# A change to a kernel

A Trainium2 kernel in raw Bass. Each change is traced through the code before it is run; then its result is given, and at the end why.

## The inputs

From the reference program:

~~~python
kernel_name = 'mk_decoder_postln_d1_seqx_r2_c735e5'
~~~

The reference program's inputs, by name, type and shape:

~~~text
x: float32 [16, 224, 512]
ctx_1024: float32 [16, 750, 512]
L0_attn_Wq: float32 [32, 32]
L0_attn_Wk: float32 [32, 32]
L0_attn_Wv: float32 [32, 32]
L0_attn_Wu: float32 [512, 512]
L0_attn_bu: float32 [512]
L0_xattn_Wq: float32 [512, 512]
L0_xattn_bq: float32 [512]
L0_xattn_Wk: float32 [512, 512]
L0_xattn_bk: float32 [512]
L0_xattn_Wv: float32 [512, 512]
L0_xattn_bv: float32 [512]
L0_ffn_wf: float32 [512, 512]
L0_ffn_uf: float32 [512, 512]
L0_ffn_bf: float32 [512]
L0_ffn_wi: float32 [512, 512]
L0_ffn_ui: float32 [512, 512]
L0_ffn_bi: float32 [512]
L0_ffn_wc: float32 [512, 512]
L0_ffn_uc: float32 [512, 512]
L0_ffn_bc: float32 [512]
L0_ffn_wo: float32 [512, 512]
L0_ffn_uo: float32 [512, 512]
L0_ffn_bo: float32 [512]
L0_ffn_in_c: float32 [512]
~~~

## The kernel

This version passes the check below. Parts that the changes do not touch are left out, as marked.

~~~python
from contextlib import ExitStack
import numpy as np
import concourse.bass as bass
from concourse import mybir
F32 = mybir.dt.float32
F32R = mybir.dt.float32r
BF16 = mybir.dt.bfloat16
ALU = mybir.AluOpType
ACT = mybir.ActivationFunctionType
AX = mybir.AxisListType
B, T, D = 16, 224, 512
H, C = 16, 32
TC = 2
R = T // TC
# ... lines 15 to 18 left out
G = 4
NG = H // G
NEG = -1.0e30
EPS = 1e-5
def wait(eng, sem, value):
    if not (isinstance(value, int) and value <= 0):
        eng.wait_ge(sem, value)
def within(n, end):
    return not isinstance(n, int) or 0 <= n < end
def self_attention(nc, io, x1):
    with ExitStack() as ctx:
        def sb(name, shape, dt=F32):
            return ctx.enter_context(nc.sbuf_tensor("a_" + name, shape, dt))
        def sem(name):
            return ctx.enter_context(nc.semaphore("a_" + name))
        identity = sb("identity", [128, 128])
        identity_b = sb("identity_b", [R, R], BF16)
        mask = sb("mask", [R, G, R], BF16)
        wq3 = sb("wq3", [C, 3, C])
        wk3 = sb("wk3", [C, 3, C])
        a_f = sb("a_f", [3 * C, 3 * C])
        a_stack = sb("a_stack", [3 * C, 3 * C], F32R)
        wv_diag = sb("wv_diag", [128, 128])
        wu_raw = sb("wu_raw", [128, KC, D])
# ... lines 43 to 51 stand in the diff
        nmax = sb("nmax", [R, 2, TC, G])
        rsum = sb("rsum", [R, 2, TC, G])
        rinv = sb("rinv", [R, 2, TC, G])
        p0 = sb("p0", [R, 2, G, R])
        p1 = sb("p1", [R, 2, G, T])
        pt0_hi = sb("pt0_hi", [R, 2, G, T], F32R)
        pt0_lo = sb("pt0_lo", [R, 2, G, T], F32R)
        pt1_hi = sb("pt1_hi", [R, 2, G, R], F32R)
        pt1_lo = sb("pt1_lo", [R, 2, G, R], F32R)
        yt_hi = sb("yt_hi", [128, NG, T], F32R)
        yt_lo = sb("yt_lo", [128, NG, T], F32R)
        xres = sb("xres", [R, TC, D])
# ... lines 64 to 71 left out
        ps_s = ctx.enter_context(nc.psum_tensor("a_ps_s", [128, 3, 512], F32))
        ps_t = ctx.enter_context(nc.psum_tensor("a_ps_t", [128, 3, 512], F32))
        ps_y = ctx.enter_context(nc.psum_tensor("a_ps_y", [128, 2, 512], F32))
        const_ready = sem("const_ready")
        w_in = sem("w_in")
        diag_in = sem("diag_in")
        bu_in = sem("bu_in")
        prep_id = sem("prep_id")
# ... lines 80 to 87 stand in the diff
        vh_done = sem("vh_done")
        vl_done = sem("vl_done")
        z_done = sem("z_done")
        zh_done = sem("zh_done")
        zl_done = sem("zl_done")
        s_done = sem("s_done")
# ... lines 94 to 96 left out
        norm_done = sem("norm_done")
# ... lines 98 to 100 left out
        pv_done = sem("pv_done")
        yh_done = sem("yh_done")
        yl_done = sem("yl_done")
        wu_done = sem("wu_done")
        xb_done = sem("xb_done")
# ... lines 106 to 112 left out
        STEPS = B * NG
        block = ctx.enter_context(nc.Block())
        @block.sync
        def _(sp):
            for j in range(3):
                sp.dma_start(wq3[:, j, :], io["wq"]).then_inc(w_in, 16)
                sp.dma_start(wk3[:, j, :], io["wk"]).then_inc(w_in, 16)
            sp.dma_start(wu_raw[:], io["wu_t"].rearrange("(k p) e -> p k e", p=128)).then_inc(w_in, 16)
            sp.wait_ge(const_ready, 1)
            for g in range(G):
                sp.dma_start(wv_diag[C * g:C * g + C, C * g:C * g + C], io["wv"]).then_inc(diag_in, 16)
# ... lines 124 to 159 stand in the diff
            pe.wait_ge(const_ready, 5)
            pe.wait_ge(w_in, 7 * 16)
            pe.wait_ge(diag_in, 4 * 16)
            pe.matmul(ps_y[0:3 * C, 0, 0:3 * C], wq3[:, :, :], wk3[:, :, :], start=True, stop=True).then_inc(prep_mm, 1)
            for k in range(KC):
                if k >= 2:
                    pe.wait_ge(prep_dve, k)
                pe.matmul(ps_s[:, k % 2, :], wv_diag[:], wu_raw[:, k, :], start=True, stop=True).then_inc(prep_mm, 1)
            def z(n, g):
                if not within(n, STEPS):
                    return
# ... lines 171 to 178 stand in the diff
                    return
# ... lines 180 to 186 stand in the diff
                for half in range(2):
# ... lines 188 to 194 stand in the diff
            def t(n, g):
                if not within(n, STEPS):
                    return
                wait(pe, norm_done, 2 * (n + 1))
                for half in range(2):
                    wait(pe, ptl_done, 3 * (n - 1) + half + 1)
                    for h in (2 * half, 2 * half + 1):
                        at = (h % 2) * T
                        pe.transpose(ps_t[0:R, half, at:at + R], p0[:, g % 2, h, :], identity[0:R, 0:R])
                        mm = pe.transpose(ps_t[0:R, half, at + R:at + T], p1[:, g % 2, h, 0:R], identity[0:R, 0:R])
                    mm.then_inc(t_done, 1)
                wait(pe, ptl_done, 3 * n)
                for h in range(G):
                    mm = pe.transpose(ps_t[0:R, 2, h * R:h * R + R], p1[:, g % 2, h, R:T], identity[0:R, 0:R])
                mm.then_inc(t_done, 1)
            def pv(n, g, b):
                if not within(n, STEPS):
# ... lines 212 to 218 stand in the diff
                        wait(pe, r_done, TC * (b - 1) + half + 1)
                    terms = ((v_hi, pt0_hi, pt1_hi), (v_hi, pt0_lo, pt1_lo), (v_lo, pt0_hi, pt1_hi))
                    for i, (v, pt0, pt1) in enumerate(terms):
                        pe.matmul(ps_y[:, half, 0:2 * T], v[:, g % 2, 0, :], pt0[:, g % 2, 2 * half:2 * half + 2, :],
                                  start=(i == 0), stop=False, skip_group_check=True)
                        later = ps_y[:, half, 0:2 * T].rearrange("p (h t) -> p h t", h=2)[:, :, R:T]
                        mm = pe.matmul(later, v[:, g % 2, 1, :], pt1[:, g % 2, 2 * half:2 * half + 2, :],
                                       start=False, stop=(i == 2), skip_group_check=True)
                    mm.then_inc(pv_done, 1)
            def wu(b):
# ... lines 229 to 235 stand in the diff
                    for y, w in ((yt_hi, w_hi), (yt_hi, w_lo), (yt_lo, w_hi)):
                        for k in range(KC):
                            mm = pe.matmul(ps_y[0:R, c, :], y[:, k, c * R:c * R + R], w[:, k, :],
                                           start=(i == 0), stop=(i == 3 * KC - 1))
                            i += 1
                    mm.then_inc(wu_done, 1)
            pe.wait_ge(prep_dve, 1 + KC)
            z(0, 0)
            z(1, 1)
# ... lines 245 to 256 stand in the diff
                steps(b)
            steps(B - 1)
            steps(B)
        @block.scalar
        def _(act):
            act.wait_ge(prep_mm, 1)
            act.activation(a_f[:], ps_y[0:3 * C, 0, 0:3 * C], ACT.Copy, scale=float(D) ** -0.5).then_inc(prep_act, 1)
            act.wait_ge(prep_act, 1)
            act.activation(a_stack[:], a_f[:], ACT.Copy).then_inc(prep_act, 1)
            for k in range(KC):
                act.wait_ge(prep_mm, 2 + k)
                act.activation(w_hi[:, k, :], ps_s[:, k % 2, :], ACT.Copy).then_inc(prep_act, 1)
            def exp(n, g, banks):
                if not within(n, STEPS):
                    return
                wait(act, t_done, 3 * (n - 1))
                for bank in banks:
                    wait(act, max_done, 3 * n + bank + 1)
                    c = 0 if bank == 0 else 1
                    for h in range(G) if bank == 0 else (2 * bank - 2, 2 * bank - 1):
                        src = ps_s[0:R, 0, h * R:h * R + R] if c == 0 else ps_s[0:R, bank, (h % 2) * T:(h % 2) * T + T]
                        e = act.activation((p1 if c else p0)[:, g % 2, h, :], src, ACT.Exp, bias=nmax[:, g % 2, c, h:h + 1],
                                           accum_out=rsum[:, g % 2, c, h:h + 1])
                    e.then_inc(exp_done, 1)
            def pth(n, g):
                if not within(n, STEPS):
                    return
                wait(act, pv_done, 2 * (n - 1))
                for half in range(2):
                    wait(act, t_done, 3 * n + half + 1)
# ... lines 287 to 301 stand in the diff
                wait(act, s_done, 3 * (n - 1))
                for half in range(2):
                    wait(act, z_done, 2 * n + half + 1)
                    act.activation(zs[:, g % 2, 2 * half:2 * half + 2, :], ps_y[0:3 * C, half, 0:2 * T], ACT.Copy).then_inc(zh_done, 1)
            zh(0, 0)
            zh(1, 1)
# ... lines 308 to 319 stand in the diff
                steps(b)
            steps(B - 1)
            steps(B)
        @block.vector
        def _(dve):
            dve.wait_ge(prep_act, 2)
            dve.tensor_tensor(a_stack[2 * C:3 * C, :], a_f[2 * C:3 * C, :], a_stack[2 * C:3 * C, :], ALU.subtract).then_inc(prep_dve, 1)
            for k in range(KC):
                dve.wait_ge(prep_act, 3 + k)
                dve.tensor_tensor(w_lo[:, k, :], ps_s[:, k % 2, :], w_hi[:, k, :], ALU.subtract).then_inc(prep_dve, 1)
# ... lines 330 to 344 stand in the diff
                wait(dve, s_done, 3 * n + 1)
                dve.tensor_reduce(nmax[:, g % 2, 0, :], ps_s[0:R, 0, 0:G * R].rearrange("p (h t) -> p h t", h=G),
                                  AX.X, ALU.max, negate=True).then_inc(max_done, 1)
                for bank in (1, 2):
                    wait(dve, s_done, 3 * n + bank + 1)
                    dve.tensor_reduce(nmax[:, g % 2, 1, 2 * bank - 2:2 * bank], ps_s[0:R, bank, 0:2 * T].rearrange("p (h t) -> p h t", h=2),
                                      AX.X, ALU.max, negate=True).then_inc(max_done, 1)
            def inverse(n, g):
                if not within(n, STEPS):
                    return
                wait(dve, exp_done, 3 * (n + 1))
                wait(dve, norm_done, 2 * (n - 1))
                dve.reciprocal(rinv[:, g % 2, :, :], rsum[:, g % 2, :, :]).then_inc(rinv_done, 1)
            def ptl(n, g):
                if not within(n, STEPS):
                    return
                for half in range(2):
                    wait(dve, pth_done, 3 * n + half + 1)
                    part = slice(2 * half, 2 * half + 2)
                    dve.tensor_tensor(pt0_lo[:, g % 2, part, :], ps_t[0:R, half, 0:2 * T], pt0_hi[:, g % 2, part, :], ALU.subtract)                       .then_inc(ptl_done, 1)
                wait(dve, pth_done, 3 * (n + 1))
                dve.tensor_tensor(pt1_lo[:, g % 2, :, :], ps_t[0:R, 2, 0:G * R], pt1_hi[:, g % 2, :, :], ALU.subtract)                   .then_inc(ptl_done, 1)
            def yl(n, g, half):
                if not within(n, STEPS):
                    return
                wait(dve, yh_done, 2 * n + half + 1)
                for h in (2 * half, 2 * half + 1):
                    y = dve.tensor_tensor(yt_lo[C * h:C * h + C, g, :], ps_y[C * h:C * h + C, half, (h % 2) * T:(h % 2) * T + T],
                                          yt_hi[C * h:C * h + C, g, :], ALU.subtract)
                y.then_inc(yl_done, 1)
            def zl(n, g):
                if not within(n, STEPS):
                    return
                for half in range(2):
                    wait(dve, zh_done, 2 * n + half + 1)
                    low = zs[2 * C:3 * C, g % 2, 2 * half:2 * half + 2, :]
                    dve.tensor_tensor(low, ps_y[2 * C:3 * C, half, 0:2 * T], low, ALU.subtract).then_inc(zl_done, 1)
            def residual(b):
                if not within(b, B):
                    return
                wait(dve, xb_done, b + 1)
                for c in range(TC):
                    wait(dve, wu_done, TC * b + c + 1)
                    dve.tensor_tensor(r[:, c, :], ps_y[0:R, c, :], xb[:, c, :], ALU.add).then_inc(r_done, 1)
# ... lines 389 to 400 left out
            def norm(b):
                if not within(b, B):
                    return
                wait(dve, rstd_done, b + 1)
                wait(dve, stored, 16 * b)
                for c in range(TC):
                    dve.tensor_scalar(xn[:, c, :], r[:, c, :], mv[:, c, 0:1], rstd[:, c, :], ALU.subtract, ALU.mult)\
# ... lines 408 to 432 stand in the diff
                steps(b)
            steps(B - 1)
            steps(B)
        @block.gpsimd
        def _(pool):
            pool.memset(wv_diag[:], 0.0).then_inc(const_ready, 1)
# ... lines 439 to 444 left out
            pool.affine_select(out=mask[:], in_=mask[:], compare_op=ALU.is_ge, fill=NEG, base=0,
                               pattern=[[0, G], [-1, R]], channel_multiplier=1).then_inc(prep_id, 1)
            pool.wait_ge(prep_id, 2)
            pool.tensor_copy(identity_b[:], identity[0:R, 0:R]).then_inc(const_ready, 1)
            pool.wait_ge(bu_in, 16)
            def xl(n, g):
# ... lines 451 to 472 stand in the diff
            def residual_bias(b):
                if not within(b, B):
                    return
                wait(pool, res_in, 16 * (b + 1))
                wait(pool, r_done, TC * b)
                pool.tensor_tensor(xb[:], xres[:], bu_all[:, :].rearrange("p (a d) -> p a d", a=1).to_broadcast((R, TC, D)), ALU.add)\
                    .then_inc(xb_done, 1)
                wait(pool, xb_done, b + 1)
            def power(b):
                if not within(b, B):
                    return
                wait(pool, veps_done, b + 1)
                wait(pool, xn_done, TC * b)
                pool.tensor_tensor(rstd[:], veps[:], mhalf[:], ALU.pow).then_inc(rstd_done, 1)
# ... lines 487 to 500 stand in the diff
            steps(1)
            with pool.Fori(2, B - 1) as b:
                steps(b)
            steps(B - 1)
            steps(B)
def split_weights(nc, name, plan):
    with ExitStack() as ctx:
# ... lines 508 to 518 left out
        def _(act):
            for i, (_, hi, _) in enumerate(plan):
                act.wait_ge(landed[i % 2], 16 * (i // 2 + 1))
                act.activation(hi[:], raw[i % 2][:], ACT.Copy).then_inc(rounded, 1)
        @block.vector
        def _(dve):
            for i, (_, hi, lo) in enumerate(plan):
                dve.wait_ge(rounded, i + 1)
                dve.tensor_tensor(lo[:], raw[i % 2][:], hi[:], ALU.subtract).then_inc(split, 1)
def cross_attention(nc, io, x1, x2):
    with ExitStack() as ctx:
        def sb(name, shape, dt=F32):
            return ctx.enter_context(nc.sbuf_tensor("x_" + name, shape, dt))
        def sem(name):
            return ctx.enter_context(nc.semaphore("x_" + name))
# ... lines 534 to 543 left out
        split_weights(nc, "x_wv", [(io["xwv_t"], wv_hi, wv_lo)])
        weight_products(nc, io, identity, m_hi, m_lo, zbias, kbias, qk_bias, bv_all, mhalf)
# ... lines 546 to 576 left out
        ps_s = ctx.enter_context(nc.psum_tensor("x_ps_s", [128, 4, 512], F32))
# ... lines 578 to 594 left out
        s_done = sem("s_done")
# ... lines 596 to 620 left out
        def _(sp):
            def loads(b):
# ... lines 623 to 627 left out
                sp.dma_start(ct_raw[:], io["ct"][b].rearrange("(k p) t -> p k t", p=128)).then_inc(ct_in, 16)
                wait(sp, cxl_done, XC * b)
                sp.dma_start(cx_raw[:], io["cx"][b].rearrange("(c p) d -> p c d", p=XR)).then_inc(cx_in, 16)
            def store(b):
                sp.wait_ge(xn_done, TC * (b + 1))
                sp.dma_start(x2[b].rearrange("(c p) d -> p c d", p=R), xn[:]).then_inc(stored, 16)
            loads(0)
            loads(1)
            with sp.Fori(2, B) as b:
                loads(b)
                store(b - 2)
            store(B - 2)
            store(B - 1)
            sp.wait_ge(stored, 16 * B)
        @block.tensor
        def _(pe):
# ... lines 644 to 652 left out
            def p_turn(b):
                wait(pe, exp_done, TC * (b + 1))
                for j in range(XC):
                    for c in range(TC):
                        mm = pe.transpose(ps_s[0:XR, j // 2, (j % 2) * T + c * R:(j % 2) * T + c * R + R],
# ... lines 658 to 670 left out
            def ot(b):
                wait(pe, ptl_done, b + 1)
                wait(pe, cxl_done, XC * (b + 1))
                wait(pe, x1tl_done, min(b + 2, B) if isinstance(b, int) else b + 2)
# ... lines 675 to 682 left out
            def s(b):
# ... lines 684 to 686 left out
                for c in range(TC):
                    i = 0
                    for z, x in ((zt_hi, ct_hi), (zt_hi, ct_lo), (zt_lo, ct_hi)):
                        for k in range(KC):
                            for half in range(2):
                                mm = pe.matmul(ps_s[0:R, 2 * c + half, 0:XH + 1], z[:, k, c * R:c * R + R],
                                               x[:, k, half * XH:half * XH + XH + 1], start=(i == 0), stop=(i == 3 * KC - 1))
                            i += 1
                    mm.then_inc(s_done, 1)
            def out(b):
                wait(pe, otl_done, b + 1)
                wait(pe, ztl_done, min(b + 2, B) if isinstance(b, int) else b + 2)
# ... lines 699 to 720 left out
            with pe.Fori(1, B) as b:
# ... lines 722 to 724 left out
        def _(act):
            def x1th(b):
                wait(act, x1t_done, b + 1)
                wait(act, zt_done, b)
                act.activation(x1t_hi[:, 0:2, :], ps_g[:, 0, 0:2 * T], ACT.Copy)
                act.activation(x1t_hi[:, 2:4, :], ps_g[:, 1, 0:2 * T], ACT.Copy).then_inc(x1th_done, 1)
            def cth(b):
                wait(act, ct_in, 16 * (b + 1))
                wait(act, s_done, TC * b)
                for k in range(KC):
                    act.activation(ct_hi[:, k, 0:TX], ct_raw[:, k, :], ACT.Copy).then_inc(cth_done, 1)
            def pth(b):
                wait(act, pt_done, b + 1)
                wait(act, ot_done, b)
                for j in range(XC // 2):
                    a = act.activation(pt_hi[:, 2 * j:2 * j + 2, :], ps_s[0:XR, j, 0:2 * T], ACT.Copy)
                a.then_inc(pth_done, 1)
            def zth(b):
                wait(act, zt_done, b + 1)
                wait(act, s_done, TC * b)
# ... lines 745 to 747 left out
            def oth(b):
                wait(act, ot_done, b + 1)
                wait(act, out_done, b)
                act.activation(ot_hi[:, 0:2, :], ps_g[:, 0, 0:2 * T], ACT.Copy)
                act.activation(ot_hi[:, 2:4, :], ps_g[:, 1, 0:2 * T], ACT.Copy).then_inc(oth_done, 1)
            def cxh(b):
                wait(act, cx_in, 16 * (b + 1))
                wait(act, ot_done, b)
                for j in range(XC):
                    act.activation(cx_hi[:, j, :], cx_raw[:, j, :], ACT.Copy).then_inc(cxh_done, 1)
            def exp(b):
                wait(act, pt_done, b)
                wait(act, rinv_done, b)
                for c in range(TC):
                    wait(act, shift_done, TC * b + c + 1)
                    act.activation(p[:, c, :].rearrange("p (a t) -> p a t", a=2), ps_s[0:R, 2 * c:2 * c + 2, 0:XH],
                                   ACT.Exp, bias=shift[:, c:c + 1], accum_out=rsum[:, c:c + 1]).then_inc(exp_done, 1)
            def step(b):
# ... lines 766 to 774 left out
                if within(b, B):
                    cxh(b)
                    exp(b)
            step(0)
            with act.Fori(1, B) as b:
# ... lines 780 to 782 left out
        def _(dve):
            def x1tl(b):
                wait(dve, x1th_done, b + 1)
                dve.tensor_tensor(x1t_lo[:, 0:2, :], ps_g[:, 0, 0:2 * T], x1t_hi[:, 0:2, :], ALU.subtract)
                dve.tensor_tensor(x1t_lo[:, 2:4, :], ps_g[:, 1, 0:2 * T], x1t_hi[:, 2:4, :], ALU.subtract).then_inc(x1tl_done, 1)
# ... lines 788 to 795 left out
            def ptl(b):
                wait(dve, pth_done, b + 1)
                for j in range(XC // 2):
                    q = dve.tensor_tensor(pt_lo[:, 2 * j:2 * j + 2, :], ps_s[0:XR, j, 0:2 * T], pt_hi[:, 2 * j:2 * j + 2, :],
                                          ALU.subtract)
                q.then_inc(ptl_done, 1)
            def ztl(b):
                wait(dve, zth_done, b + 1)
                for k in range(KC):
                    q = dve.scalar_tensor_tensor(out=zt_lo[:, k, :], in0=pair(ps_h, k), scalar=zbias[:, k:k + 1],
                                                 in1=zt_hi[:, k, :], op0=ALU.add, op1=ALU.subtract)
                q.then_inc(ztl_done, 1)
            def otl(b):
                wait(dve, oth_done, b + 1)
                dve.tensor_tensor(ot_lo[:, 0:2, :], ps_g[:, 0, 0:2 * T], ot_hi[:, 0:2, :], ALU.subtract)
                dve.tensor_tensor(ot_lo[:, 2:4, :], ps_g[:, 1, 0:2 * T], ot_hi[:, 2:4, :], ALU.subtract).then_inc(otl_done, 1)
            def row_max(b):
                wait(dve, rowbias_done, b + 1)
                for c in range(TC):
                    wait(dve, s_done, TC * b + c + 1)
                    dve.tensor_reduce(smax[:, c:c + 1], ps_s[0:R, 2 * c:2 * c + 2, 0:XH], AX.XY, ALU.max).then_inc(max_done, 1)
# ... lines 817 to 820 left out
                    dve.tensor_tensor(shift[:, c:c + 1], rowbias[:, c:c + 1], biased_max[:, c:c + 1], ALU.subtract)\
# ... lines 822 to 837 left out
            def inverse(b):
                wait(dve, exp_done, TC * (b + 1))
                wait(dve, r_done, TC * b)
                dve.reciprocal(rinv[:], rsum[:]).then_inc(rinv_done, 1)
            def norm(b):
                wait(dve, rstd_done, b + 1)
                wait(dve, stored, 16 * b)
                for c in range(TC):
                    dve.tensor_scalar(xn[:, c, :], r[:, c, :], mv[:, c, 0:1], rstd[:, c, :], ALU.subtract, ALU.mult)\
                       .then_inc(xn_done, 1)
            def step(b):
# ... lines 849 to 851 left out
                if within(b - 1, B):
                    ptl(b - 1)
# ... lines 854 to 862 left out
                if within(b, B):
                    inverse(b)
            step(0)
            with dve.Fori(1, B) as b:
# ... lines 867 to 869 left out
        def _(pool):
            pool.memset(ct_hi[:, :, TX:TX + 2].bitcast(F32), 0.0).then_inc(pad_done, 1)
            pool.memset(ct_lo[:, :, TX:TX + 2].bitcast(F32), 0.0).then_inc(pad_done, 1)
            def step(b):
                if within(b, B):
                    for k in range(KC):
                        wait(pool, cth_done, KC * b + k + 1)
                        pool.tensor_tensor(ct_lo[:, k, 0:TX], ct_raw[:, k, :], ct_hi[:, k, 0:TX], ALU.subtract).then_inc(ctl_done, 1)
                    for j in range(XC):
                        wait(pool, cxh_done, XC * b + j + 1)
                        pool.tensor_tensor(cx_lo[:, j, :], cx_raw[:, j, :], cx_hi[:, j, :], ALU.subtract).then_inc(cxl_done, 1)
# ... lines 881 to 890 left out
            with pool.Fori(1, B) as b:
                step(b)
            step(B)
def weight_products(nc, io, identity, m_hi, m_lo, zbias, kbias, qk_bias, bv_all, mhalf):
    with ExitStack() as ctx:
# ... lines 896 to 910 left out
        def _(sp):
            sp.dma_start(wq[:], io["xwq"].rearrange("(k p) e -> p k e", p=128)).then_inc(w_in, 16)
            sp.dma_start(wk[:], io["xwk"].rearrange("(k p) e -> p k e", p=128)).then_inc(w_in, 16)
            sp.dma_start(bv_all[:], io["xbv"].rearrange("(a d) -> a d", a=1).to_broadcast((R, D))).then_inc(w_in, 16)
            with nc.allow_non_contiguous_dma(reason="biases by partition"):
                sp.dma_start(bq[:], io["xbq"].rearrange("(k p a) -> p k a", p=128, a=1)).then_inc(w_in, 16)
                sp.dma_start(bk[:], io["xbk"].rearrange("(k p a) -> p k a", p=128, a=1)).then_inc(w_in, 16)
# ... lines 918 to 927 left out
        def _(dve):
# ... lines 929 to 932 left out
            for dk in range(KC):
                dve.wait_ge(hi_done, dk + 1)
                dve.tensor_tensor(m_lo[:, dk, :], ps[:, dk, :], m_hi[:, dk, :], ALU.subtract).then_inc(lo_done, 1)
# ... lines 936 to 940 left out
        def _(act):
            for dk in range(KC):
                act.wait_ge(mm_done, dk + 1)
                act.activation(m_hi[:, dk, :], ps[:, dk, :], ACT.Copy).then_inc(hi_done, 1)
# ... lines 945 to 960 left out
def feed_forward(nc, io, x2, out):
    with ExitStack() as ctx:
# ... lines 963 to 967 left out
        recurrence(nc, io, x2, identity, c_hi, c_lo, wo, uo)
        output_gate(nc, io, x2, out, identity, c_hi, c_lo, wo, uo)
def recurrence(nc, io, x2, identity, c_hi, c_lo, wo, uo):
    GATES = ("f", "i", "c")
    HC = KC // 2
    with ExitStack() as ctx:
        def sb(name, shape, dt=F32):
            return ctx.enter_context(nc.sbuf_tensor("f_" + name, shape, dt))
        def sem(name):
            return ctx.enter_context(nc.semaphore("f_" + name))
# ... lines 978 to 980 left out
        plan = [(io[n + "_t"], *w[n]) for n in w] + [(io["uo_t"], *uo), (io["wo_t"], *wo)]
# ... lines 982 to 1017 left out
        def _(sp):
# ... lines 1019 to 1024 left out
            with nc.allow_non_contiguous_dma(reason="biases by partition"):
                for j, n in enumerate(GATES):
                    sp.dma_start(bias_raw[:, j, :], io["b" + n].rearrange("(k p) -> p k", p=128)).then_inc(b_in, 16)
                sp.dma_start(c0[:], io["in_c"].rearrange("(k p) -> p k", p=128)).then_inc(b_in, 16)
# ... lines 1029 to 1031 left out
            with sp.Fori(1, B) as b:
                load(b)
        @block.gpsimd
        def _(pool):
# ... lines 1036 to 1040 left out
            for i in range(6, 8):
# ... lines 1042 to 1046 left out
                pool.tensor_tensor(lo[:], w_raw[i % 3][:], hi[:], ALU.subtract).then_inc(w_split, 1)
        @block.tensor
        def _(pe):
# ... lines 1050 to 1058 left out
            def x_part(b):
                wait(pe, xtl_done, b + 1)
                for half in range(2):
                    for j, n in enumerate(GATES):
                        bank = 3 * half + j
                        if isinstance(b, int) and b == 0 and half == 0:
                            pe.wait_ge(w_split, j + 1)
                        wait(pe, act_done, 6 * (b - 1) + bank + 1)
                        for k2 in range(HC):
                            i = 0
                            for wp, xp in ((0, xt_hi), (1, xt_hi), (0, xt_lo)):
                                for k in range(KC):
                                    m = HC * half + k2
                                    mm = pe.matmul(region(bank, k2), w["w" + n][wp][:, k, 128 * m:128 * m + 128], xp[:, k, :],
                                                   start=(k2 == 0 and i == 0), stop=False, skip_group_check=True)
                                    i += 1
                mm.then_inc(xpart_done, 1)
            def c_part(b):
                wait(pe, cl_done, 2 * (b + 1))
                for half in range(2):
                    for j, n in enumerate(GATES):
                        bank = 3 * half + j
                        if isinstance(b, int) and b == 0 and half == 0:
                            pe.wait_ge(w_split, 3 + j + 1)
                        for k2 in range(HC):
                            i = 0
                            for up, cp in ((0, c_hi), (1, c_hi), (0, c_lo)):
                                for k in range(KC):
                                    m = HC * half + k2
                                    mm = pe.matmul(region(bank, k2), w["u" + n][up][:, k, 128 * m:128 * m + 128], cp[:, k, :],
                                                   start=False, stop=(i == 3 * KC - 1), skip_group_check=True)
# ... lines 1090 to 1098 left out
            with pe.Fori(1, B - 1) as b:
# ... lines 1100 to 1102 left out
        def _(act):
            act.wait_ge(b_in, 64)
            act.activation(bias[:, 0:2, :], bias_raw[:, 0:2, :], ACT.Copy, scale=0.5).then_inc(bias_done, 1)
            act.activation(bias[:, 2, :], bias_raw[:, 2, :], ACT.Copy).then_inc(bias_done, 1)
            act.wait_ge(bias_done, 2)
            def xth(b):
                wait(act, xt_done, b + 1)
                wait(act, xpart_done, b)
                act.activation(xt_hi[:, 0:2, :], ps_x[:, 0, 0:2 * T], ACT.Copy)
                act.activation(xt_hi[:, 2:4, :], ps_x[:, 1, 0:2 * T], ACT.Copy).then_inc(xth_done, 1)
# ... lines 1113 to 1127 left out
            for i in range(6):
                act.wait_ge(w_in[i % 3], 16 * (i // 3 + 1))
                act.activation(plan[i][1][:], w_raw[i % 3][:], ACT.Copy).then_inc(w_rounded, 1)
            step(0)
            with act.Fori(1, B - 1) as b:
# ... lines 1133 to 1135 left out
        def _(dve):
            def start():
# ... lines 1138 to 1144 left out
                dve.tensor_tensor(c_lo[:], c[:], c_hi[:], ALU.subtract).then_inc(cl_done, 2)
            def xtl(b):
                wait(dve, xth_done, b + 1)
                dve.tensor_tensor(xt_lo[:, 0:2, :], ps_x[:, 0, 0:2 * T], xt_hi[:, 0:2, :], ALU.subtract)
                dve.tensor_tensor(xt_lo[:, 2:4, :], ps_x[:, 1, 0:2 * T], xt_hi[:, 2:4, :], ALU.subtract).then_inc(xtl_done, 1)
            def state(b):
# ... lines 1151 to 1164 left out
                for half in range(2):
# ... lines 1166 to 1171 left out
                    dve.tensor_tensor(c_lo[:, cols, :], c[:, cols, :], c_hi[:, cols, :], ALU.subtract).then_inc(cl_done, 1)
# ... lines 1173 to 1177 left out
            for i in range(6):
                dve.wait_ge(w_rounded, i + 1)
                dve.tensor_tensor(plan[i][2][:], w_raw[i % 3][:], plan[i][1][:], ALU.subtract).then_inc(w_split, 1)
# ... lines 1181 to 1183 left out
            with dve.Fori(1, B - 1) as b:
                step(b)
            step(B - 1, more=False)
def output_gate(nc, io, x2, out, identity, c_hi, c_lo, wo, uo):
    SLOTS = 4
    with ExitStack() as ctx:
        def sb(name, shape, dt=F32):
            return ctx.enter_context(nc.sbuf_tensor("o_" + name, shape, dt))
        def sem(name):
            return ctx.enter_context(nc.semaphore("o_" + name))
# ... lines 1194 to 1229 left out
        def _(sp):
            sp.dma_start(bo_all[:], io["bo"].rearrange("(a d) -> a d", a=1).to_broadcast((R, D))).then_inc(bo_in, 16)
# ... lines 1232 to 1234 left out
            def store(n, s):
                sp.wait_ge(y_done, n + 1)
                sp.dma_start(out[n].rearrange("(c p) d -> p c d", p=R), y[:, s, :, :]).then_inc(stored[s], 16)
            for u in range(SLOTS):
                load(u, u)
            with sp.Fori(1, B // SLOTS) as i:
                for u in range(SLOTS):
                    load(SLOTS * i + u, u)
                    store(SLOTS * (i - 1) + u, u % 2)
            for u in range(SLOTS):
                store(B - SLOTS + u, u % 2)
# ... lines 1246 to 1248 left out
        def _(pe):
# ... lines 1250 to 1288 left out
            with pe.Fori(1, B // SLOTS - 1) as i:
# ... lines 1290 to 1292 left out
        def _(act):
            def xth(n, u):
# ... lines 1295 to 1298 left out
                for k in range(2):
                    a = act.activation(xt_hi[:, u % 2, 2 * k:2 * k + 2, :], ps_x[:, u % 2, k, 0:2 * T], ACT.Copy)
# ... lines 1301 to 1313 left out
            with act.Fori(1, B // SLOTS - 1) as i:
# ... lines 1315 to 1317 left out
        def _(dve):
# ... lines 1319 to 1323 left out
            def xtl(n, u):
# ... lines 1325 to 1328 left out
                for k in range(2):
                    v = dve.tensor_tensor(xt_lo[:, s, 2 * k:2 * k + 2, :], ps_x[:, s, k, 0:2 * T], xt_hi[:, s, 2 * k:2 * k + 2, :],
                                          ALU.subtract)
# ... lines 1332 to 1377 left out
        def _(pool):
# ... lines 1379 to 1384 left out
            def power(n, u):
                wait(pool, veps_done, n + 1)
                wait(pool, y_done, n - 1)
                pool.tensor_tensor(rstd[:, u % 2, :, :], veps[:, u % 2, :, :], mhalf[:], ALU.pow).then_inc(rstd_done, 1)
# ... lines 1389 to 1401 left out
def kernel(**inputs):
# ... lines 1403 to 1428 left out
    arrays, io = {}, {}
    for name, array in laid_out.items():
        arrays["in_" + name] = np.ascontiguousarray(array)
        io[name] = nc.dram_tensor("in_" + name, array.shape, F32, kind="ExternalInput").ap()
# ... lines 1433 to 1436 left out
~~~

## The check

Each version is built for the chip and then run in the instruction-level simulator with its race detector on. The run must end, and the outputs must be finite and agree with the reference within bounds. A version can fail by a data race, a semaphore race, a deadlock, NaN or inf, wrong values, a read of memory that it has not written, or a refusal by the build. The simulator fills memory that was never written with NaN and refuses most reads of bytes that still belong to an earlier tile. The race detector takes semaphore waits and drains, with what follows from them, as order. Queue order serves between TensorE's matmuls and transposes, except in the row-tile case below; on another engine it does not order a compute instruction's write after an earlier compute instruction's read, whatever the distance. It also counts as data races, when nothing orders them, two engines on one PSUM bank and 32-partition quadrant, reads included; two matmuls from different row tiles of one tiling mode into one bank and quadrant; and two Pool instructions in which different Q7 cores both read or both write the same 16 partitions, the cores being counted from each operand's start partition. A wait on an engine's compute instruction covers its earlier compute instructions. Most reads of SBUF or PSUM bytes last written under another tensor's name are refused, padding included.

## Change 1, to the kernel above

~~~diff
--- before.py
+++ after.py
@@ -43,9 +43,9 @@
         w_hi = sb("w_hi", [128, KC, D], F32R)
         w_lo = sb("w_lo", [128, KC, D], F32R)
         bu_all = sb("bu_all", [R, D])
-        xs_raw = sb("xs_raw", [3 * C, 2, G, T])
-        xs = sb("xs", [3 * C, 2, G, T], F32R)
-        v_raw = sb("v_raw", [R, 2, TC, 128])
+        xs_raw = sb("xs_raw", [3 * C, NG, G, T])
+        xs = sb("xs", [3 * C, NG, G, T], F32R)
+        v_raw = sb("v_raw", [R, NG, TC, 128])
         v_hi = sb("v_hi", [R, 2, TC, 128], F32R)
         v_lo = sb("v_lo", [R, 2, TC, 128], F32R)
         zs = sb("zs", [3 * C, 2, G, T], F32R)
@@ -80,8 +80,8 @@
         prep_mm = sem("prep_mm")
         prep_act = sem("prep_act")
         prep_dve = sem("prep_dve")
-        xs_in = [sem(f"xs_in{i}") for i in range(2)]
-        v_in = [sem(f"v_in{i}") for i in range(2)]
+        xs_in = [sem(f"xs_in{i}") for i in range(NG)]
+        v_in = [sem(f"v_in{i}") for i in range(NG)]
         res_in = sem("res_in")
         xh_done = sem("xh_done")
         xl_done = sem("xl_done")
@@ -124,36 +124,39 @@
             sp.dma_start(bu_all[:], io["bu"].rearrange("(a d) -> a d", a=1).to_broadcast((R, D))).then_inc(bu_in, 16)
             def loads(b, g):
                 n = NG * b + g
-                wait(sp, xl_done, n - 1)
+                wait(sp, xl_done, n - 3)
                 for j in range(3):
-                    sp.dma_start(xs_raw[C * j:C * j + C, g % 2, :, :],
-                                 io["xt"][b, :, G * g:G * g + G, :]).then_inc(xs_in[g % 2], 16)
+                    sp.dma_start(xs_raw[C * j:C * j + C, g, :, :],
+                                 io["xt"][b, :, G * g:G * g + G, :]).then_inc(xs_in[g], 16)
                 if g >= 2:
                     values(b, g - 2)
                 elif within(b - 1, B):
                     values(b - 1, g + 2)
-                if g == 1:
-                    wait(sp, xb_done, b)
-                    sp.dma_start(xres[:], io["x"][b].rearrange("(c p) d -> p c d", p=R)).then_inc(res_in, 16)
-                    if within(b - 2, B):
-                        store(b - 2)
+                if g == 1 and within(b - 1, B):
+                    residual_input(b - 1)
+                    if within(b - 3, B):
+                        store(b - 3)
             def values(b, g):
-                wait(sp, vl_done, NG * b + g - 1)
-                sp.dma_start(v_raw[:, g % 2, :, :], io["x"][b, :, 128 * g:128 * g + 128]
-                             .rearrange("(c p) d -> p c d", p=R)).then_inc(v_in[g % 2], 16)
+                wait(sp, vl_done, NG * b + g - 3)
+                sp.dma_start(v_raw[:, g, :, :], io["x"][b, :, 128 * g:128 * g + 128]
+                             .rearrange("(c p) d -> p c d", p=R)).then_inc(v_in[g], 16)
+            def residual_input(b):
+                wait(sp, xb_done, b)
+                sp.dma_start(xres[:], io["x"][b].rearrange("(c p) d -> p c d", p=R)).then_inc(res_in, 16)
             def store(b):
                 sp.wait_ge(xn_done, TC * (b + 1))
                 sp.dma_start(x1[b].rearrange("(c p) d -> p c d", p=R), xn[:]).then_inc(stored, 16)
-            for b in range(2):
+            for b in range(3):
                 for g in range(NG):
                     loads(b, g)
-            with sp.Fori(2, B) as b:
+            with sp.Fori(3, B) as b:
                 for g in range(NG):
                     loads(b, g)
             values(B - 1, 2)
             values(B - 1, 3)
-            store(B - 2)
-            store(B - 1)
+            residual_input(B - 1)
+            for b in range(B - 3, B):
+                store(b)
             sp.wait_ge(stored, 16 * B)
         @block.tensor
         def _(pe):
@@ -171,8 +174,8 @@
                 wait(pe, xl_done, n + 1)
                 for half in range(2):
                     wait(pe, zl_done, 2 * (n - 1) + half + 1)
-                    wait(pe, yl_done, 2 * (n - 4) + half + 1)
-                    pe.matmul(ps_y[0:3 * C, half, 0:2 * T], a_stack[:], xs[:, g % 2, 2 * half:2 * half + 2, :],
+                    wait(pe, yl_done, 2 * (n - 5) + half + 1)
+                    pe.matmul(ps_y[0:3 * C, half, 0:2 * T], a_stack[:], xs[:, g, 2 * half:2 * half + 2, :],
                               start=True, stop=True).then_inc(z_done, 1)
             def s(n, g):
                 if not within(n, STEPS):
@@ -180,7 +183,7 @@
                 wait(pe, zl_done, 2 * (n + 1))
                 wait(pe, exp_done, 3 * (n - 1) + 1)
                 for h in range(G):
-                    pe.matmul(ps_s[0:R, 0, h * R:h * R + R], zs[:, g % 2, h, 0:R], xs[:, g % 2, h, 0:R],
+                    pe.matmul(ps_s[0:R, 0, h * R:h * R + R], zs[:, g % 2, h, 0:R], xs[:, g, h, 0:R],
                               start=(h == 0), stop=False, skip_group_check=True)
                 pe.matmul(ps_s[0:R, 0, 0:G * R], identity_b[:], mask[:, :, :], start=False, stop=True,
                           skip_group_check=True).then_inc(s_done, 1)
@@ -188,7 +191,7 @@
                     wait(pe, exp_done, 3 * (n - 1) + half + 2)
                     for h in range(2):
                         pe.matmul(ps_s[0:R, 1 + half, h * T:h * T + T], zs[:, g % 2, 2 * half + h, R:T],
-                                  xs[:, g % 2, 2 * half + h, :], start=(h == 0), stop=False, skip_group_check=True)
+                                  xs[:, g, 2 * half + h, :], start=(h == 0), stop=False, skip_group_check=True)
                     diagonal = ps_s[0:R, 1 + half, 0:2 * T].rearrange("p (h t) -> p h t", h=2)[:, :, R:T]
                     pe.matmul(diagonal, identity_b[:], mask[:, 0:2, :], start=False, stop=True,
                               skip_group_check=True).then_inc(s_done, 1)
@@ -212,7 +215,7 @@
                     return
                 wait(pe, ptl_done, 3 * (n + 1))
                 wait(pe, vl_done, n + 1)
-                last_z = min(n + 3, STEPS - 1) if isinstance(n, int) else n + 3
+                last_z = min(n + 4, STEPS - 1) if isinstance(n, int) else n + 4
                 for half in range(2):
                     wait(pe, zl_done, 2 * last_z + half + 1)
                     if g == 0:
@@ -229,7 +232,7 @@
                 if not within(b, B):
                     return
                 wait(pe, yl_done, 2 * NG * (b + 1))
-                last_z = min(NG * b + 7, STEPS - 1) if isinstance(b, int) else NG * b + 7
+                last_z = min(NG * b + 8, STEPS - 1) if isinstance(b, int) else NG * b + 8
                 for c in range(TC):
                     wait(pe, zl_done, 2 * last_z + c + 1)
                     i = 0
@@ -245,12 +248,12 @@
             def steps(b):
                 for g in range(NG):
                     n = NG * b + g
+                    pv(n - 3, (g - 3) % NG, b if g == 3 else b - 1)
                     s(n, g)
+                    z(n + 2, (g + 2) % NG)
+                    t(n - 1, (g - 1) % NG)
                     if g == 2:
                         wu(b - 1)
-                    pv(n - 2, (g - 2) % NG, b if g >= 2 else b - 1)
-                    t(n - 1, (g - 1) % NG)
-                    z(n + 2, (g + 2) % NG)
             steps(0)
             steps(1)
             with pe.Fori(2, B - 1) as b:
@@ -287,15 +290,16 @@
                     act.activation(pt0_hi[:, g % 2, 2 * half:2 * half + 2, :], ps_t[0:R, half, 0:2 * T], ACT.Copy).then_inc(pth_done, 1)
                 wait(act, t_done, 3 * (n + 1))
                 act.activation(pt1_hi[:, g % 2, :, :], ps_t[0:R, 2, 0:G * R], ACT.Copy).then_inc(pth_done, 1)
-            def yh(n, g, b, half):
-                if not within(n, STEPS):
-                    return
-                wait(act, pv_done, 2 * n + half + 1)
+            def yh(n, g, b):
+                if not within(n, STEPS):
+                    return
                 if g == 0:
                     wait(act, wu_done, TC * b)
-                for h in (2 * half, 2 * half + 1):
-                    y = act.activation(yt_hi[C * h:C * h + C, g, :], ps_y[C * h:C * h + C, half, (h % 2) * T:(h % 2) * T + T], ACT.Copy)
-                y.then_inc(yh_done, 1)
+                for half in range(2):
+                    wait(act, pv_done, 2 * n + half + 1)
+                    for h in (2 * half, 2 * half + 1):
+                        y = act.activation(yt_hi[C * h:C * h + C, g, :], ps_y[C * h:C * h + C, half, (h % 2) * T:(h % 2) * T + T], ACT.Copy)
+                    y.then_inc(yh_done, 1)
             def zh(n, g):
                 if not within(n, STEPS):
                     return
@@ -308,12 +312,11 @@
             def steps(b):
                 for g in range(NG):
                     n = NG * b + g
-                    exp(n, g, (0, 1))
-                    yh(n - 2, (g - 2) % NG, b, 0)
-                    exp(n, g, (2,))
-                    yh(n - 2, (g - 2) % NG, b, 1)
+                    yh(n - 3, (g - 3) % NG, b)
+                    exp(n, g, (0,))
+                    zh(n + 2, (g + 2) % NG)
+                    exp(n, g, (1, 2))
                     pth(n - 1, (g - 1) % NG)
-                    zh(n + 2, (g + 2) % NG)
             steps(0)
             steps(1)
             with act.Fori(2, B - 1) as b:
@@ -330,15 +333,15 @@
             def xh(n, g, b):
                 if not within(n, STEPS):
                     return
-                wait(dve, xs_in[g % 2], 48 * (2 * b + g // 2 + 1))
-                wait(dve, s_done, 3 * (n - 1))
-                dve.tensor_copy(xs[:, g % 2, :, :], xs_raw[:, g % 2, :, :]).then_inc(xh_done, 1)
+                wait(dve, xs_in[g], 48 * (b + 1))
+                wait(dve, s_done, 3 * (n - 3))
+                dve.tensor_copy(xs[:, g, :, :], xs_raw[:, g, :, :]).then_inc(xh_done, 1)
             def vh(n, g, b):
                 if not within(n, STEPS):
                     return
-                wait(dve, v_in[g % 2], 16 * (2 * b + g // 2 + 1))
+                wait(dve, v_in[g], 16 * (b + 1))
                 wait(dve, pv_done, 2 * (n - 1))
-                dve.tensor_copy(v_hi[:, g % 2, :, :], v_raw[:, g % 2, :, :]).then_inc(vh_done, 1)
+                dve.tensor_copy(v_hi[:, g % 2, :, :], v_raw[:, g, :, :]).then_inc(vh_done, 1)
             def smax(n, g):
                 if not within(n, STEPS):
                     return
@@ -408,25 +411,25 @@
                        .then_inc(xn_done, 1)
             xh(0, 0, 0)
             xh(1, 1, 0)
+            xh(2, 2, 0)
             zl(0, 0)
             zl(1, 1)
             def steps(b):
                 for g in range(NG):
                     n = NG * b + g
+                    yl(n - 3, (g - 3) % NG, 0)
+                    xh(n + 3, (g + 3) % NG, b + (g + 3) // NG)
+                    yl(n - 3, (g - 3) % NG, 1)
                     smax(n, g)
-                    xh(n + 2, (g + 2) % NG, b + (g + 2) // NG)
+                    zl(n + 2, (g + 2) % NG)
+                    vh(n - 1, (g - 1) % NG, b if g else b - 1)
+                    inverse(n, g)
+                    ptl(n - 1, (g - 1) % NG)
                     if g == 2:
                         residual(b - 1)
-                    yl(n - 2, (g - 2) % NG, 0)
-                    inverse(n, g)
-                    yl(n - 2, (g - 2) % NG, 1)
-                    vh(n, g, b)
-                    if g == 2:
                         statistics(b - 1)
                     if g == 3:
                         norm(b - 1)
-                    ptl(n - 1, (g - 1) % NG)
-                    zl(n + 2, (g + 2) % NG)
             steps(0)
             steps(1)
             with dve.Fori(2, B - 1) as b:
@@ -451,22 +454,23 @@
                 if not within(n, STEPS):
                     return
                 wait(pool, xh_done, n + 1)
-                wait(pool, norm_done, 2 * (n - 2))
-                wait(pool, vl_done, n - 2)
-                low = xs[C:2 * C, g % 2, :, :]
-                pool.tensor_tensor(low, xs_raw[C:2 * C, g % 2, :, :], low, ALU.subtract).then_inc(xl_done, 1)
+                wait(pool, norm_done, 2 * (n - 3))
+                wait(pool, vl_done, n - 4)
+                low = xs[C:2 * C, g, :, :]
+                pool.tensor_tensor(low, xs_raw[C:2 * C, g, :, :], low, ALU.subtract).then_inc(xl_done, 1)
             def vl(n, g):
                 if not within(n, STEPS):
                     return
                 wait(pool, vh_done, n + 1)
+                wait(pool, xl_done, min(n + 5, STEPS) if isinstance(n, int) else n + 5)
                 wait(pool, pv_done, 2 * (n - 1))
-                pool.tensor_tensor(v_lo[:, g % 2, :, :], v_raw[:, g % 2, :, :], v_hi[:, g % 2, :, :], ALU.subtract)\
+                pool.tensor_tensor(v_lo[:, g % 2, :, :], v_raw[:, g, :, :], v_hi[:, g % 2, :, :], ALU.subtract)\
                     .then_inc(vl_done, 1)
             def normalise(n, g):
                 if not within(n, STEPS):
                     return
                 wait(pool, rinv_done, n + 1)
-                wait(pool, xl_done, min(n + 3, STEPS) if isinstance(n, int) else n + 3)
+                wait(pool, xl_done, min(n + 4, STEPS) if isinstance(n, int) else n + 4)
                 for c, p, w in ((0, p0, R), (1, p1, T)):
                     inv = rinv[:, g % 2, c, :].rearrange("p (h a) -> p h a", a=1).to_broadcast((R, G, w))
                     pool.tensor_tensor(p[:, g % 2, :, :], p[:, g % 2, :, :], inv, ALU.mult).then_inc(norm_done, 1)
@@ -487,14 +491,15 @@
                 wait(pool, rstd_done, b + 1)
             xl(0, 0)
             xl(1, 1)
+            xl(2, 2)
             def steps(b):
                 for g in range(NG):
                     n = NG * b + g
-                    xl(n + 2, (g + 2) % NG)
+                    xl(n + 3, (g + 3) % NG)
+                    vl(n - 1, (g - 1) % NG)
+                    if g == 3:
+                        power(b - 1)
                     normalise(n, g)
-                    vl(n, g)
-                    if g == 2:
-                        power(b - 1)
                     if g == 3:
                         residual_bias(b)
             steps(0)
~~~

### Trace

1. The hunks, in order.
 - `xs_raw`, `xs`, `v_raw`: two slots become NG = 4.
 - `xs_in`, `v_in`: four semaphores each.
 - SP: `loads` waits `xl_done` n-3, `values` waits `vl_done` -3, `residual_input(b-1)` and `store(b-3)` come one batch later, and the prologue is three batches.
 - PE `z`: waits `yl_done` at n-5 and indexes `xs` by g. `s` indexes `xs` by g.
 - `pv`: `last_z` is n+4. `wu`: `last_z` is 4b+8.
 - PE order: pv(n-3), s(n), z(n+2), t(n-1), wu.
 - ACT: `yh` becomes one call. Order: yh(n-3), exp bank 0, zh(n+2), exp banks 1 and 2, pth(n-1).
 - DVE `xh`/`vh`: new slots and counts. Order: yl half 0, xh(n+3), yl half 1, smax, zl(n+2), vh(n-1), inverse, ptl(n-1), residual, statistics, norm.
 - Pool: `xl` and `normalise` waits are shifted, and `vl` gains a wait on `xl_done`. Order: xl(n+3), vl(n-1), power, normalise, residual_bias.

2. Space. `xs_raw` and `xs` grow from 7168 to 14336 bytes per partition, and `v_raw` from 2048 to 4096, so the growth is 16384 bytes. The visible tensors come to about 118 KB, and those in left-out lines (xb, r, xn and small ones) plausibly add 12 KB. The Trainium skill's SBUF page gives about 208 KiB usable. Four more semaphores are added. New operands keep partition starts 0, 32 and 64, so legality is unchanged.

3. `xs` slots. xh(m) waits `s_done` 3(m-3), so s(m-4) is complete. That is the last reader of slot m%4, and it follows z(m-4) and xl(m-4). For m=3, 4, 7 the waits are 0, 3 and 12. Loads(n) waits `xl_done` n-3, so xl(n-4) has read `xs_raw`, and it in turn waited for xh(n-4). The count 48*(b+1) on `xs_in[g]` matches three DMAs per batch, and the next group is issued only after the previous group was consumed. The slot and batch arguments agree: g=0 gives xh(4b+3, 3, b), g=1 gives batch b+1.

4. `v` slots. values(m) waits `vl_done` m-3, so vl(m-4) is done. vh(m) and vl(m) wait `pv_done` 2(m-1), so pv(m-2), the reader of `v_hi`/`v_lo` slot m%2, is done. `b if g else b-1` gives the right batch for vh(n-1).

5. Can Pool instructions with different core mappings meet? xl starts at partition 32, while vl, normalise and power start at 0. xl(n+3) waits `norm_done` 2n and `vl_done` n-1, which cover normalise(n-1) and vl(n-2). power and residual_bias end in their own waits. vl(n-1) waits `xl_done` n+4, exactly xl(n+3). At n=60, vl(59) waits 64 and xl(63) has just been issued, so the cap fits. These are ordered.

6. Deadlock within a step. PE pv(n-3) needs ptl(n-3), vl(n-3) and zl(n+1), all from earlier steps. z(n+2) needs yl(n-3), which needs yh(n-3), first on ACT. zh(n+2) needs s(n) and z(n+2). exp bank 0 needs smax, placed before zl on DVE. inverse then gets exp banks 1 and 2, and normalise(n) follows. wu(b-1), at n=4b+2, needs zl up to 4b+4 = n+2, and DVE issues it before residual. norm(b-1) needs power(b-1), which Pool issues at g=3 before normalise. No cycle appears.

7. SP cycle. store(b-3) at load 4b+1 needs norm(b-3), at DVE step 4b-5. DVE then needs only loads up to 4b-2, already issued. residual_input(b-1) needs residual_bias(b-2), Pool step 4b-5. The tail stores 13, 14, 15 after residual_input(15), and norm(13) needs store(12), issued at loop b=15. It advances.

8. `zs` and probability buffers. zh(n+2) waits `s_done` 3(n+1), so s(n) has finished with its slot. pth(n-1) waits `pv_done` 2(n-2), so pv(n-3) is done with that slot. smax rewrites nmax after s(n), which waited for exp(n-1).

9. `ps_y` in a middle step. Order per bank: pv(n-3), yh, yl(n-3), z(n+2), zh, zl(n+2), then pv(n-2). z waits `yl_done` 2(n-3)+half+1. pv(m) waits `zl_done` for m+4, which equals zl(n+2) for m=n-2. That zl follows z, which waited for the previous yl. So each pv is protected from the previous pv's readers only through a z that stands between them.

10. What protects pv when no z stands between? z(m) ends at m=63, issued in step 61.
 - Step 62: pv(59) waits zl(63), which follows yl(58). wu(14) then waits `yl_done` 120, so yl(59) is done.
 - Step 63: pv(60) has g=0 and waits `r_done`, so wu(14)'s bank is drained. z(65) returns at `within`.
 - Step 64: pv(61) has g=1. The previous contents of both banks are pv(60)'s output, read by yh(60) on ACT and yl(60) on DVE at their step 63.

11. The waits of pv(61) are `ptl_done` 186, `vl_done` 62 and `zl_done` 2*63+half+1. DVE issues ptl(61) in its step 62, before yl(60) in step 63. vl(61) depends on vh(61), DVE step 62. zl(63) is DVE step 61. The g=0 branch is not taken. None covers yl(60) or yh(60).

12. Can earlier PE waits in step 63 supply the order? s(63) waits zl(63) and exp(62). exp(62) is in ACT step 62, before yh(60) in ACT step 63. t(62) waits `norm_done` 126, from inverse(62) in DVE step 62, and `ptl_done` up to 186, ptl(61). No PE wait reaches a step 63 instruction of ACT or DVE. The full body of `pv` is printed, so no hidden wait remains there.

13. Comparison with the old order: ptl(61) stood after yl(60) in the same DVE step 62, and old pv(61) waited for that ptl. Moving pv and yl a step later while ptl(n-1) stayed breaks this coverage. The same gap recurs for pv(62) at step 65: it waits ptl(62), DVE step 63, while yl(61) is in step 64. The start=True matmul of pv(61) thus overwrites ps_y bank `half` with no order after the ACT and DVE reads of the same bank and quadrants.

14. Other ends: wu(15) waits `yl_done` 128, so its writes are safe. residual(b) overwriting r after norm(b-1) is ordered through zl(4b+8) and wu. The visible softmax and residual arithmetic is unchanged, so no value fault is met sooner.

15. Weighing: slots, counts, Pool mapping and progress all hold. In the drain of the pipeline, pv(61) and pv(62) reuse PSUM banks unprotected from the previous yh/yl reads. The missing order exists on every schedule, so the forecast is a race report on ps_y between TensorE and ScalarE or VectorE near the end of self-attention.

Verdict before the run: it fails with a data race (chance of passing: 6 in 100).

### Result

The version failed with a data race.

~~~text
PsumBankConflict: PSUM bank conflict (core 0): PE WRITE(a_ps_y) and the earlier Activation READ(a_ps_y) both use PSUM bank 6, partitions 0-31, and nothing orders them: the earlier instruction is Activation instruction #1065 and engine PE is only synchronized with Activation instructions through #1064.
Prior Instruction I-1910 : ACT Activation wait:S[a_pv_done]>=121 out=[dt.float32r@a_yt_hi_set:[[896, 32], [1, 224]]] in=[dt.float32@a_ps_y_set:[[1024, 32], [1, 224]], 0, 1, 0] func=ActivationFunctionType.Copy 
Current Instruction I-1250 :  PE Matmult wait:S[a_zl_done]>=127 out=[dt.float32@a_ps_y_set:[[1024, 128], [1, 448]]] in=[dt.float32r@a_pt0_hi_set+896:[[1792, 112], [1, 448]], dt.float32r@a_v_hi_set+256:[[512, 112], [1, 128]]] start_tensor_calc=True stop_tensor_calc=False tile_size=(128, 128) tile_position=(0, 0) 
~~~

## Trying a fix

Steps 10 to 13 found this. I-1250, with `zl_done` 127 and both operands in slot 1, is half 0 of `pv(61)`. I-1910, with `pv_done` 121, is `yh(60)`. `pv` itself must wait for `yl` of n-1, which also covers `pv(62)` and `pv(63)`.

~~~diff
--- before.py
+++ after.py
@@ -219,4 +219,5 @@
                 for half in range(2):
                     wait(pe, zl_done, 2 * last_z + half + 1)
+                    wait(pe, yl_done, 2 * (n - 1) + half + 1)
                     if g == 0:
                         wait(pe, r_done, TC * (b - 1) + half + 1)
~~~

`yl(n-1)` waits for the matching `yh`, so one count orders both readers of the bank before `pv(n)`. DVE issues that `yl` at the head of the step before the one with `pv(n)`, so no cycle arises, and in middle steps `z(n+4)` already waited for the same count. For n = 0 the counts are -1 and 0 and are skipped. `wu(15)` already waits 128. What remains is a fault hidden in the last steps or in left-out lines. Chance of passing: 90 in 100.

The patched version passed the check.

The pass confirms that the missing order was `pv` against the earlier `yh` and `yl`; the patched version was not run on a chip. The patch cures the fault. In middle steps it adds no order, because `z(n+4)` already waited for the same count, so the change stands whole. The same line also guards `pv(62)` and `pv(63)`, so no other place needs mending; the run did not test those calls apart.

## Why change 1 failed

The Trainium skill's PSUM page gives the deciding rule: two engines with no order between them may not use one bank and quadrant. It says the chip neither arbitrates nor stalls, so an overlap corrupts data there, and the matmul can also overwrite unread values. Before the change, `wait(pe, ptl_done, 3 * (n + 1))` protected these lines, since DVE issued the last `yl` ahead of that `ptl`.

The trace in hindsight. The forecast was right, and steps 10 to 13 decided it.

Step 9 is too wide in "only through a z": a `pv` with g = 0 is also covered by the `yl_done` wait of the `wu` before it.

Step 14 is false in "ordered through zl(4b+8) and wu" for b = 15: `last_z` is capped at 63, zl(63) belongs to DVE step 61, and norm(14) to step 63. The order comes from wu(15) waiting `yl_done` 128.

Steps 13 and 15 name pv(61) and pv(62); pv(63), in step 66, is exposed in the same way (not run), since ptl(63) is in DVE step 64 and yl(62) in step 65.

The 12 KB in step 2 was a guess about left-out lines; the simulator runs settle that the build fits. The patched version's pass settles, for the checker, the doubts over slots, Pool cores and progress.

To carry over. When a software pipeline is deepened by one step, trace its drain: where an order between two users of a buffer or PSUM bank ran through a stage that has already ended, or through a neighbour stage that did not move, find the wait that still covers the last users.
